# A change to a kernel

A Trainium2 kernel in raw Bass. Each change is traced through the code before it is run; then its result is given, and at the end why.

## The inputs

From the reference program:

~~~python
kernel_name = 'mk_cond_resid_d1_seqx_r2_324d77'
_drawn_inputs = setup_inputs
def setup_inputs(seed: int=0):
    np.random.seed(seed)
    _w = jnp.asarray
    def _rec_inputs():
        import jax
        import jax.numpy as jnp
        _rk = jax.random.key(seed)
        x = 7.22e-05 + 1 * jax.random.normal(jax.random.fold_in(_rk, 1), (16, 512, 1024), jnp.float32)
        _lenS = 512 - jax.random.randint(jax.random.fold_in(_rk, 7), (16,), 0, max(1, 512 // 4) + 1, jnp.int32)
        _lenS2 = 512 - jax.random.randint(jax.random.fold_in(_rk, 8), (16,), 0, max(1, 512 // 4) + 1, jnp.int32)
        cond_2048 = jax.random.bernoulli(jax.random.fold_in(_rk, 11), 0.5063, (16, 1024)).astype(jnp.float32)
        return (x, cond_2048)
    x, cond_2048 = _rec_inputs()
    def _L0_cond_setup():
        import jax, jax.numpy as jnp
        import numpy as np
        NH = 8
        NEG = -1e+30
        key = jax.random.key(seed)
        k1, k2, k3, k4 = jax.random.split(key, 4)
        B, D, T = (4, 512, 1024)
        x = jax.random.normal(k1, (B, D, T), dtype=jnp.float32)
        mask = jax.random.randint(k2, (B, T), 0, 2).astype(jnp.float32)
        lim = float(np.sqrt(6.0 / (D + D)))
        Wq = jax.random.uniform(k3, (D, D), dtype=jnp.float32, minval=-lim, maxval=lim)
        Wo = jax.random.uniform(k4, (D, D), dtype=jnp.float32, minval=-lim, maxval=lim)
        return {'x': x, 'mask': mask, 'Wq': Wq, 'Wo': Wo}
    _L0_cond_all = _L0_cond_setup()
    _L0_cond_in = {k: v for k, v in _L0_cond_all.items() if k in ('Wq', 'Wo')}
    del _L0_cond_all
    return {'x': x, 'cond_2048': cond_2048, 'L0_cond_Wq': _L0_cond_in['Wq'], 'L0_cond_Wo': _L0_cond_in['Wo']}
def setup_inputs(seed=0):
    import zlib
    import numpy as np
    out = dict(_drawn_inputs(seed))
    spreads = {}
    factors = {}
    for name, (base, spread) in spreads.items():
        noise = np.random.default_rng([zlib.crc32(name.encode()), seed]).standard_normal(out[name].shape)
        drawn = base * np.exp(spread * noise) if base else spread * noise
        out[name] = jnp.asarray(drawn.astype(out[name].dtype))
    for name, factor in factors.items():
        out[name] = (out[name] * factor).astype(out[name].dtype)
    return out
~~~

## The kernel

This version passes the check below. Parts that the changes do not touch are left out, as marked.

~~~python
from contextlib import ExitStack
import concourse.bass as bass
from concourse import mybir
P = 128
F32 = mybir.dt.float32
F32R = mybir.dt.float32r
BF16 = mybir.dt.bfloat16
F16 = mybir.dt.float16
I32 = mybir.dt.int32
ALU = mybir.AluOpType
ACT = mybir.ActivationFunctionType
AX = mybir.AxisListType
HEADS = 8
DK = 64
PAIRS = HEADS // 2
NEG = -1e30
SLOTS = 4
OPA, OPB, OPY, OPX = range(4)
class Form:
    def __init__(self, name, NT, R, T, NP, NA, split):
        self.name, self.NT, self.R, self.T = name, NT, R, T
        self.C = NT * R
        self.H = self.C // 2
        self.NTALL = -(-T // R)
        self.RL = T - R * (self.NTALL - 1)
        self.NTAIL = self.NTALL - NT
        self.NP, self.NA = NP, NA
        self.split = split
    def rows(self, k):
        return self.RL if k == self.NTALL - 1 else self.R
def misc_jobs(form, has_prev, has_next):
    NT = form.NT
    table = {(h, k): [] for h in range(HEADS) for k in range(NT)}
    steps = list(table)
    for h in range(HEADS):
        if h % 2 == 1 and (h < 7 or has_next):
            table[h, 0].append(("V", ((h + 1) // 2, 0)))
            table[h, 1].append(("V", ((h + 1) // 2, 1)))
        if h > 0 or has_prev:
            table[h, 2].append(("L", h - 1))
    for at, pair in (((0, 3), (2, 1)), ((1, 3), (3, 0)), ((2, 3), (3, 1)), ((4, 2), (4, 0)), ((4, 3), (4, 1)),
                     ((5, 3), (5, 0)), ((6, 3), (5, 1)), ((7, 3), (6, 0))):
        if at < (4, 0) or has_next:
            table[at].append(("proj", pair))
    if has_prev:
        for k, at in enumerate(out_steps(form)):
            table[at].append(("out", k))
    if has_next:
        for k in range(NT):
            table[steps[3 * NT + k + (1 if form.split else 0)]].append(("xT", k))
        table[6, 0].append(("xbar", 0))
        table[6, 1].append(("w", 0))
    for h in range(HEADS - 1 + has_next):
        table[h, 0].append(("mT", h + 1))
    for jobs in table.values():
        assert all(name not in TWO_PARTS for name, _ in jobs[:-2])
    return table
TWO_PARTS = ("proj", "out", "w")
LATE = ("proj", "out", "w", "mT")
def out_steps(form):
    return [(1, 2), (1, 4), (2, 0), (2, 2), (2, 4)] if form.NT == 5 else \
        [(0, 5), (0, 5), (0, 6), (0, 6), (0, 7), (0, 7), (1, 1), (1, 3)]
def pool_jobs(form, has_prev, has_next):
    NT, NTAIL = form.NT, form.NTAIL
    table = {(h, k): [] for h in range(HEADS) for k in range(NT)}
    steps = list(table)
    scatters = [steps[steps.index(at) + (1 if form.split else 2)] for at in out_steps(form)]
    gathers = [max(steps[steps.index(at) + 2], (1, 4)) for at in scatters]
    if has_prev:
        for i, at in enumerate(scatters):
            table[at].append(("scatter", i))
    else:
        for i in range(NTAIL):
            table[steps[2 * NT + i]].append(("add_w_first", i))
            table[steps[3 * NT + i]].append(("scatter_tail_first", i))
    if has_next:
        for i in range(NTAIL):
            table[steps[1 + i]].append(("gather", NT + i))
            table[[(6, 3), (6, 4), (7, 0), (7, 1), (7, 2)][i]].append(("add_w", i))
            table[7, min(3 + i // 2, 4)].append(("scatter_tail", i))
        for i in range(NT):
            table[gathers[i]].append(("gather", i))
    return table
def vector_jobs(form, has_prev, has_next):
    table = {(h, k, a): [] for h in range(HEADS) for k in range(form.NT) for a in range(2)}
    for h in range(HEADS):
        if h > 0 or has_prev:
            for quarter, at in enumerate([(2, 1), (3, 0), (3, 1), (4, 0)]):
                table[(h, *at)].append(("reciprocal", quarter))
            table[h, 4, 1].append(("scale", 0))
            if not form.split:
                table[h, 4, 1].append(("scale", 1))
        if form.split and (h > 1 or has_prev):
            table[h, 0, 0].append(("scale", 1))
            table[h, 1, 1].append(("ctx_low", 0))
    if has_next:
        table[(3, 0, 0) if form.split else (2, 3, 1)].append(("masks", 0))
        table[(3, 0, 1) if form.split else (2, 4, 1)].append(("zero_masked", 0))
        steps = [(h, *at) for h in (4, 5) for at in ((0, 1), (1, 0), (1, 1), (2, 0), (3, 0))]
        for i in range(1, form.NTALL):
            table[steps[i - 1]].append(("sum_tokens", i))
    return table
def front_jobs(form):
    return ([("xT", k, -1) for k in range(form.NT)] + [("proj", (0, 0), 0), ("proj", (0, 1), 0)]
            + [("V", (0, 0), 0), ("V", (0, 1), 0), ("proj", (1, 0), 0), ("proj", (1, 1), 0)]
            + [("proj", (2, 0), 0), ("mT", 0, 0), ("xbar", 0, -1), ("w", 0, -1)])
def tail_jobs(form):
    return [("L", -1, 0)] + [("out", k, 0) for k in range(form.NT)]
def with_banks(form):
    def give(jobs, start, two_back):
        out = []
        for i, (name, arg, back) in enumerate(jobs):
            out.append((name, arg, (start + i) % 2, two_back[-2]))
            two_back = [two_back[-1], (name, arg, back)]
        return out, two_back
    def give_table(table, start, two_back):
        steps = list(table)
        flat, two_back = give([(*job, 0) for at in steps for job in table[at]], start, two_back)
        flat = iter(flat)
        return {at: [next(flat) for _ in table[at]] for at in steps}, two_back
    def one_later(two_back):
        return [(name, arg, back - 1) for name, arg, back in two_back]
    def count(table):
        return sum(map(len, table.values()))
    tables = [misc_jobs(form, False, True), misc_jobs(form, True, True), misc_jobs(form, True, False)]
    assert count(tables[1]) % 2 == 0
    front, end = give(front_jobs(form), 0, [None, None])
    at = len(front)
    first, end = give_table(tables[0], at, end)
    at += count(tables[0])
    mid, same_end = give_table(tables[1], at, one_later(end))
    assert same_end == end
    last, end = give_table(tables[2], at, one_later(end))
    tail, _ = give(tail_jobs(form), at + count(tables[2]), one_later(end))
    return front, first, mid, last, tail
def at_least(eng, sem, value):
    if not isinstance(value, int) or value > 0:
        eng.wait_ge(sem, value)
def wait_alone(eng, sem, value, passed):
    if not isinstance(value, int) or value > 0:
        eng.wait_ge(sem, value)
        eng.sem_inc(passed, 1)
def attention_kernel(nc, x_rows, mask_t, wq, wqT, woT, out_rows, B, T, D):
    KD = D // P
    TT = T // P
    forms = [Form("small", 5, 108, T, 4, 2, True), Form("middle", 5, 116, T, 4, 2, True),
             Form("full", 8, 128, T, 2, 1, False)]
    SCALE = float(DK) ** -0.5
    with ExitStack() as ctx:
        def sb(name, shape, dt, stack=ctx):
            return stack.enter_context(nc.sbuf_tensor(name, shape, dt))
        def psum(name, shape, dt):
            return ctx.enter_context(nc.psum_tensor(name, shape, dt))
        def sem(name):
            return ctx.enter_context(nc.semaphore(name))
        ST = [psum(f"scores{i}", [P, 512], F32) for i in range(3)]
        MX = [psum(f"max_scores{i}", [P, 512], F32) for i in range(2)]
        CT = psum("ctx_psum", [P, 512], F32)
        MB = [psum(f"misc{i}", [P, 512], F32) for i in range(2)]
        G = sb("G", [P, KD, D], F32)
# ... lines 161 to 186 left out
        wlo_done = sem("wlo_done")
        pacc_step, idx_copied, tail_added = sem("pacc_step"), sem("idx_copied"), sem("tail_added")
        sp_passed, pool_passed = sem("sp_passed"), sem("pool_passed")
        dup = [sem(f"dup{i}") for i in range(SLOTS)]
        mrow_put = [sem(f"mrow_put{i}") for i in range(2)]
        gathered = [sem(f"gathered{i}") for i in range(TT)]
        scattered = [sem(f"scattered{i}") for i in range(TT)]
        gathered_tail = sem("gathered_tail")
        scattered_tail = [sem(f"scattered_tail{i}") for i in range(2)]
        start = ExitStack()
# ... lines 197 to 207 left out
            def keep(name, shape, dt, stack=own, t=t, f=f):
                t[name] = sb(f"{f.name}_{name}", shape, dt, stack)
# ... lines 210 to 265 left out
        plans = [with_banks(f) for f in forms]
        def run_batches(eng, form, plan, batch, tail):
            front, first, mid, last, tail_plan = plan
            batch(0, 0, first, False, True)
            batch(1, 1, mid, True, True)
            with eng.Fori(2, B - 2, 2) as b:
                batch(b, 0, mid, True, True)
                batch(b + 1, 1, mid, True, True)
            batch(B - 2, 0, mid, True, True)
            batch(B - 1, 1, last, True, False)
            tail(tail_plan)
        def ctx_chunk(f, pair, par):
            return KD if f.split and pair == 0 and par == 1 else pair
        def fitting_form(eng, body):
            eng.wait_ge(pos_done, 2)
            n = eng.value_load(n_max_i[0:1, 0:1], min_val=0, max_val=T)
            with eng.If(n <= forms[0].C):
                body(forms[0], tensors[0], plans[0])
            with eng.Else():
                with eng.If(n <= forms[1].C):
                    body(forms[1], tensors[1], plans[1])
                with eng.Else():
                    body(forms[2], tensors[2], plans[2])
        @block.sync
        def _(sp):
# ... lines 291 to 293 left out
            def body(f, t, plan):
                NT, R = f.NT, f.R
                def copy_operands(s, h):
                    slot, r0, stage = h % SLOTS, DK * (h % 2), (h // 2) % 2
                    hi = t["H"][r0:r0 + DK, stage, :]
                    lo = t["L"][r0:r0 + DK, stage, :]
                    wait_alone(sp, lo_done, s - h % 2 + 2, sp_passed)
                    wait_alone(sp, s_ready, 2 * NT * (s - SLOTS + 1), sp_passed)
                    for op, half, src in ((OPA, 0, hi), (OPA, 1, lo), (OPB, 0, hi), (OPB, 1, hi), (OPY, 0, hi),
                                          (OPX, 0, lo)):
                        sp.dma_start(t["ops"][DK * half:DK * half + DK, slot, op, :].bitcast(F32),
                                     src.bitcast(F32)).then_inc(dup[slot], 16)
                def put_max_row(s, h):
                    wait_alone(sp, mrow_done, s + 1, sp_passed)
                    sp.dma_start(t["ops"][DK:DK + 1, h % SLOTS, OPX, :].bitcast(F32).rearrange("o (k r) -> o k r", r=R),
                                 t["mrow"][:, h % 2, :].bitcast(F32)).then_inc(mrow_put[h % 2], 16)
# ... lines 310 to 313 left out
                put_max_row(0, 0)
                def batch(b, par, table, has_prev, has_next):
                    for h in range(HEADS):
                        s = HEADS * b + h
                        if h < HEADS - 1 or has_next:
                            put_max_row(s + 1, h + 1)
                        if h < HEADS - 3 or has_next:
                            copy_operands(s + 3, h + 3)
# ... lines 322 to 324 left out
        def _(pool):
# ... lines 326 to 328 left out
            nc.gpsimd.memset(ones64[:], 1.0).then_inc(consts_made, 1)
            nc.gpsimd.memset(meanT[:], 1.0 / T).then_inc(consts_made, 1)
            nc.gpsimd.memset(tiny[:], 1e-30).then_inc(consts_made, 1)
            pool.wait_ge(consts_made, 6)
            nc.gpsimd.affine_select(out=ident[:], in_=ident[:], compare_op=ALU.not_equal, fill=1.0, base=0,
                                    pattern=[[-1, P]], channel_multiplier=1).then_inc(consts_made, 1)
            nc.gpsimd.affine_select(out=tri[:], in_=tri[:], compare_op=ALU.is_ge, fill=0.0, base=0,
                                    pattern=[[1, P]], channel_multiplier=-1).then_inc(consts_made, 1)
            nc.gpsimd.iota(tokid_i[:], pattern=[[P, TT], [0, B]], base=0, channel_multiplier=1).then_inc(iotas_made, 1)
            def body(f, t, plan):
                NT, R, NTALL, NTAIL = f.NT, f.R, f.NTALL, f.NTAIL
                nc.gpsimd.iota(t["tileno_i"][:], pattern=[[1, NTALL]], base=0, channel_multiplier=0).then_inc(iotas_made, 1)
                nc.gpsimd.iota(t["rowno_i"][:], pattern=[[1, R]], base=0, channel_multiplier=0).then_inc(iotas_made, 1)
                nc.gpsimd.iota(t["jidx_i"][:], pattern=[[R, NTALL]], base=0, channel_multiplier=1).then_inc(iotas_made, 1)
                nc.gpsimd.iota(t["boff_i"][:], pattern=[[T, B], [0, NTALL]], base=0, channel_multiplier=0).then_inc(iotas_made, 1)
                def copy_order(b, par, k):
                    copies = NT + (1 if NTAIL else 0)
                    if k == NT:
                        at_least(pool, scattered_tail[par], 8 * NTAIL * (b - par))
                        nc.gpsimd.tensor_copy(t["idx_cur"][:R, par, NT:], t["idx"][:R, b, NT:]).then_inc(idx_copied, 1)
                        wait_alone(pool, idx_copied, copies * b + 1, pool_passed)
                    if k < NT:
                        at_least(pool, scattered[k], 16 * (b - 1))
                        nc.gpsimd.tensor_copy(t["idx_cur"][:R, par, k:k + 1],
                                              t["idx"][:R, b, k:k + 1]).then_inc(idx_copied, 1)
                        wait_alone(pool, idx_copied, copies * b + copies - NT + k + 1, pool_passed)
                def gather(b, par, k):
                    r = f.rows(k)
                    nc.gpsimd.indirect_dma_start(
                        out=t["xg"][:r, par, k, :], out_offset=None, in_=x_rows,
                        in_offset=bass.IndirectOffsetOnAxis(ap=t["idx_cur"][:r, par, k:k + 1], axis=0),
                    ).then_inc(gathered[k] if k < NT else gathered_tail, 16)
                def scatter(par, k, done):
                    r = f.rows(k)
                    nc.gpsimd.indirect_dma_start(
                        out=out_rows, in_=t["xg"][:r, par, k, :], in_offset=None,
                        out_offset=bass.IndirectOffsetOnAxis(ap=t["idx_cur"][:r, par, k:k + 1], axis=0),
                    ).then_inc(done, 16)
                def add_w(b, par, i):
                    if i == 0:
                        at_least(pool, w_kept, b + 1)
                        at_least(pool, xsum_step, (NTALL - 1) * (b + 1))
                    r, xk = f.rows(NT + i), t["xg"][:, par, NT + i, :]
                    nc.gpsimd.tensor_tensor(xk[:r], xk[:r], t["w"][:r, par, :], ALU.add).then_inc(tail_added, 1)
                def scatter_tail(b, par, i):
                    if i == 0:
                        wait_alone(pool, tail_added, NTAIL * (b + 1), pool_passed)
                    scatter(par, NT + i, scattered_tail[par])
                def job(name, arg, b, par):
                    if name == "scatter":
                        wait_alone(pool, out_done, NT * (b - 1) + arg + 1, pool_passed)
                        scatter(1 - par, arg, scattered[arg])
                    elif name == "gather":
                        if arg <= NT:
                            copy_order(b + 1, 1 - par, arg)
                        gather(b + 1, 1 - par, arg)
                    elif name == "add_w":
                        add_w(b + 1, 1 - par, arg)
                    elif name == "scatter_tail":
                        scatter_tail(b + 1, 1 - par, arg)
                    elif name == "add_w_first":
                        add_w(b, par, arg)
                    elif name == "scatter_tail_first":
                        scatter_tail(b, par, arg)
                def add_tile(s, h, k):
                    acc, p0 = t["Pacc"][:R, h % f.NA], (NT * h + k) % f.NP
                    if k == 1:
                        at_least(pool, l_ready, s - f.NA + 1)
                        other = t["Pt"][:R, (NT * h) % f.NP]
                    else:
                        pool.wait_ge(pacc_step, (NT - 1) * s + k - 1)
                        other = acc
                    pool.wait_ge(exp_done, 2 * (NT * s + k) + 2)
                    nc.gpsimd.tensor_tensor(acc, other, t["Pt"][:R, p0], ALU.add).then_inc(pacc_step, 1)
                pool.wait_ge(idx_made, 1)
                if NTAIL:
                    copy_order(0, 0, NT)
                for k in range(NTALL):
                    if k < NT:
                        copy_order(0, 0, k)
                    gather(0, 0, k)
                if f.split:
                    for i, (w, name) in enumerate(((wqT_sb, "wqT"), (woT_sb, "woT"))):
                        pool.wait_ge(whi_done, i + 1)
                        nc.gpsimd.tensor_tensor(t[name + "_lo"][:], w[:], t[name + "_hi"][:].bitcast(F32),
                                                ALU.subtract).then_inc(wlo_done, 1)
                pool.wait_ge(idx_made, 2)
                if f.split:
                    pool.wait_ge(wlo_done, 2)
                nc.gpsimd.memset(t["ops"][DK:P, :, OPX, :].bitcast(F32), 0.0).then_inc(ops_cleared, 1)
                nc.gpsimd.memset(t["ops"][DK:P, :, OPY, :].bitcast(F32), 0.0).then_inc(ops_cleared, 1)
                pool.wait_ge(ops_cleared, 2)
                nc.gpsimd.memset(t["ops"][DK:DK + 1, :, OPY, :].bitcast(F32), 1.0).then_inc(ops_cleared, 1)
                def batch(b, par, table, has_prev, has_next):
                    jobs = pool_jobs(f, has_prev, has_next)
                    for h in range(HEADS):
                        for k in range(NT):
                            if k > 0:
                                add_tile(HEADS * b + h, h, k)
                            for name, arg in jobs[h, k]:
                                job(name, arg, b, par)
                def tail(jobs):
                    for i in range(NT):
                        pool.wait_ge(out_done, NT * (B - 1) + i + 1)
                        scatter((B - 1) % 2, i, scattered[i])
                    for i in range(NT):
                        pool.wait_ge(scattered[i], 16 * B)
                    for par in range(2):
                        at_least(pool, scattered_tail[par], 8 * NTAIL * B)
                run_batches(pool, f, plan, batch, tail)
            fitting_form(pool, body)
        @block.scalar
        def _(act):
            act.wait_ge(consts_made, 8)
            def body(f, t, plan):
                NT, R, C, H = f.NT, f.R, f.C, f.H
# ... lines 445 to 451 left out
                def job(name, arg, bank, b, par):
                    if name == "xT":
                        act.wait_ge(xT_ready, NT * (b + 1) + arg + 1)
                        at_least(act, proj_ready, 2 * PAIRS * (b + 1))
                        nc.scalar.copy(t["xcT"][:, :, R * arg:R * arg + R],
                                       MB[bank][:, 0:KD * R].rearrange("p (c r) -> p c r", c=KD)).then_inc(xT_kept, 1)
                    elif name == "xbar":
                        act.wait_ge(xbar_ready, b + 2)
                        at_least(act, w_ready, b + 1)
                        nc.scalar.copy(t["xbarT"][:].rearrange("p k n -> p (k n)"), MB[bank][:, 0:KD * P]).then_inc(xbar_kept, 1)
                    elif name == "w":
                        act.wait_ge(w_ready, b + 2)
                        at_least(act, out_done, NT * b)
                        at_least(act, tail_added, f.NTAIL * b)
                        nc.scalar.copy(t["w"][:, 1 - par, :], MB[bank][:, 0:D]).then_inc(w_kept, 1)
                    elif name == "proj":
                        g, half = arg
                        p = PAIRS * b + g
                        act.wait_ge(proj_ready, 2 * p + half + 1)
                        at_least(act, lo_done, 2 * p - 2)
                        at_least(act, dup[(2 * g) % SLOTS], 96 * (2 * b + g // 2))
                        at_least(act, dup[(2 * g + 1) % SLOTS], 96 * (2 * b + g // 2))
                        at_least(act, v_ready, 2 * p - 2)
                        cols = slice(half * H, half * H + H)
                        q = MB[bank][:, 0:H]
                        if f.split:
                            nc.scalar.copy(t["Q"][:, g % 2, cols], q).then_inc(q_kept, 1)
                            act.wait_ge(q_kept, 2 * p + half + 1)
                            q = t["Q"][:, g % 2, cols]
                        nc.scalar.copy(t["H"][:, g % 2, cols], q).then_inc(hi_done, 1)
                    elif name == "V":
                        g, part = arg
                        p = PAIRS * b + g
                        n = min(4, NT - 4 * part)
                        act.wait_ge(v_ready, 2 * p + part + 1)
                        at_least(act, pv_done, NT * (2 * p - 2))
                        nc.scalar.copy(t["V"][:R, g % 2, 4 * part:4 * part + n, :],
                                       MB[bank][:R, 0:n * P].rearrange("r (k c) -> r k c", k=n)).then_inc(v_kept, 1)
                def keep_sums(s, bank):
                    act.wait_ge(l_ready, s + 1)
                    at_least(act, ctx_done, s)
                    nc.scalar.activation(t["rsum"][:], MB[bank][:, 0:H], ACT.Identity,
                                         bias=tiny[:, 0:1]).then_inc(rsum_done, 1)
                def keep_ctx(s, h):
                    act.wait_ge(pv_done, NT * (s + 1))
                    at_least(act, ctx_done, s)
                    nc.scalar.copy(t["ctxraw"][:], CT[:, 0:H]).then_inc(ct_kept, 1)
                def ctx_high(s, h, b, par):
                    act.wait_ge(ctx_done, s + 1)
                    at_least(act, out_ready, NT * (b - 1 if h < 2 else b))
                    pr = DK * (h % 2)
                    nc.scalar.copy(t["ctxT"][pr:pr + DK, ctx_chunk(f, h // 2, par), :],
                                   t["ctx"][pr:pr + DK, :]).then_inc(ctx_hi_done, 1)
                for name, arg, bank, before in plan[0]:
                    job(name, arg, bank, 0 if name in ("proj", "V") else -1, 1)
                def batch(b, par, table, has_prev, has_next):
                    for h in range(HEADS):
                        s = HEADS * b + h
                        for k in range(NT):
                            if k == 1 and (h > 0 or has_prev):
                                keep_ctx(s - 1, h - 1)
                            n = NT * s + k
                            if h == 0 and k == 0:
                                act.wait_ge(mask_step, 3 * (b + 1))
                            at_least(act, pv_done, n - f.NP + 1)
                            ko, so = k - f.NP, s
                            while ko < 0:
                                ko, so = ko + NT, so - 1
                            at_least(act, pacc_step, (NT - 1) * so + max(ko, 1))
                            for half in range(2):
                                act.wait_ge(s_ready, 2 * n + half + 1)
                                nc.scalar.activation(t["Pt"][:R, (NT * h + k) % f.NP, half, :],
                                                     ST[(2 * (NT * h + k) + half) % 3][:R, 0:H], ACT.Exp,
                                                     bias=t["kbias"][:R, par, k:k + 1],
                                                     scale=SCALE).then_inc(exp_done, 1)
                            for name, arg, bank, before in table[h, k]:
                                if name == "L":
                                    keep_sums(s - 1, bank)
                                else:
                                    job(name, arg, bank, b, par)
                            if f.split and k == 0 and h > 1:
                                ctx_high(s - 2, h - 2, b, par)
                            elif f.split and k == 0 and has_prev:
                                ctx_high(s - 2, HEADS + h - 2, b - 1, 1 - par)
                def tail(jobs):
                    keep_ctx(HEADS * B - 1, HEADS - 1)
                    keep_sums(HEADS * B - 1, jobs[0][2])
                    if f.split:
                        ctx_high(HEADS * B - 2, HEADS - 2, B - 1, (B - 1) % 2)
                        ctx_high(HEADS * B - 1, HEADS - 1, B - 1, (B - 1) % 2)
                run_batches(act, f, plan, batch, tail)
            fitting_form(act, body)
        @block.vector
        def _(dve):
            dve.wait_ge(mask_loaded, 16)
            nc.vector.tensor_copy(mask_b[:], mask_f[:]).then_inc(mask_cast, 1)
            dve.wait_ge(iotas_made, 1)
            nc.vector.tensor_copy(tokid[:], tokid_i[:]).then_inc(pos_step, 1)
            dve.wait_ge(consts_made, 8)
            nc.vector.tensor_copy(identR[:], ident[:]).then_inc(consts_cast, 1)
            dve.wait_ge(counted, 1)
            nc.vector.tensor_copy(cnt[:].rearrange("p t b -> p (t b)"), ST[0][:, 0:TT * B]).then_inc(pos_step, 1)
            nc.vector.tensor_copy(n_all[:], ST[1][:, 0:B]).then_inc(pos_step, 1)
# ... lines 555 to 568 left out
            def body(f, t, plan):
                NT, R, C, H, NTALL = f.NT, f.R, f.C, f.H, f.NTALL
# ... lines 571 to 598 left out
                for tt in range(TT):
# ... lines 600 to 602 left out
                    if tt == 0:
                        dve.wait_ge(perm_made, 1)
                        nc.vector.tensor_tensor(t["idx"][:R, 0], ST[0][:R, 0:NTALL], t["boff"][:R, 0],
                                                ALU.add).then_inc(idx_made, 1)
                def masks(b, par):
                    n = n_all[:, bass.ds(b, 1)]
                    j = t["jidx"][:, 0:NT]
                    at_least(dve, exp_done, 2 * NT * HEADS * (b - 1))
                    at_least(dve, out_done, NT * (b - 1))
                    nc.vector.tensor_scalar(t["valid"][:, par, :], j, n, None, ALU.is_lt).then_inc(mask_step, 1)
                    nc.vector.tensor_scalar(t["inv"][:, par, :], j, n, None, ALU.is_ge).then_inc(mask_step, 1)
                    nc.vector.tensor_scalar(t["kbias"][:, par, :], j, n, NEG, ALU.is_ge, ALU.mult).then_inc(mask_step, 1)
                    dve.wait_ge(mask_step, 3 * (b + 1))
                def zero_masked(b, par, k):
                    dve.wait_ge(gathered[k], 16 * (b + 1))
                    at_least(dve, xT_ready, NT * b + k + 1 - f.NA)
                    nc.vector.tensor_scalar(t["xv"][:R, k % f.NA, :], t["xg"][:R, par, k, :], t["valid"][:R, par, k:k + 1],
                                            None, ALU.mult).then_inc(xv_done, 1)
                def sum_tokens(b, par, k):
                    acc, r = t["xsum"], f.rows(k)
                    if k == 1:
                        for i in range(NT):
                            dve.wait_ge(gathered[i], 16 * (b + 1))
                        at_least(dve, gathered_tail, 16 * f.NTAIL * (b + 1))
                        at_least(dve, xbar_ready, b)
                        other = t["xg"][:R, par, 0, :]
                    else:
                        dve.wait_ge(xsum_step, (NTALL - 1) * b + k - 1)
                        other = acc[:r]
                    nc.vector.tensor_tensor(acc[:r], other, t["xg"][:r, par, k, :], ALU.add).then_inc(xsum_step, 1)
                def reduce_max(s, h, m):
                    dve.wait_ge(mx_ready, 2 * NT * s + m + 1)
                    nc.vector.tensor_reduce(t["mxp"][:R, h % 2, m // 2, m % 2:m % 2 + 1], MX[m % 2][:R, 0:H], AX.X,
                                            ALU.max).then_inc(mx_red, 1)
                    if m == 2 * NT - 1:
                        dve.wait_ge(mx_red, 2 * NT * (s + 1))
                        at_least(dve, mT_ready, s - 1)
                        nc.vector.tensor_reduce(t["mcol"][:R, h % 2, :], t["mxp"][:R, h % 2], AX.X, ALU.max,
                                                negate=True).then_inc(mcol_done, 1)
                def job(name, arg, bank, b, par, s):
                    if name == "mT":
                        h = arg
                        dve.wait_ge(mT_ready, s + 1)
                        at_least(dve, mrow_put[h % 2], 16 * ((HEADS // 2) * b + h // 2))
                        nc.vector.tensor_copy(t["mrow"][:, h % 2, :], MB[bank][:NT, 0:R]).then_inc(mrow_done, 1)
                    elif name == "proj":
                        g, half = arg
                        p = PAIRS * b + g
                        dve.wait_ge(hi_done, 2 * p + half + 1)
                        cols = slice(half * H, half * H + H)
                        q = t["Q"][:, g % 2, cols] if f.split else MB[bank][:, 0:H]
                        nc.vector.tensor_tensor(t["L"][:, g % 2, cols], q,
                                                t["H"][:, g % 2, cols].bitcast(F32), ALU.subtract).then_inc(lo_done, 1)
                    elif name == "out":
                        finish_tile(b - 1, 1 - par, arg, bank)
                    elif name == "xT":
                        if arg + 1 < NT:
                            zero_masked(b + 1, 1 - par, arg + 1)
                    elif name == "xT_lo" and f.split:
                        dve.wait_ge(xT_kept, NT * (b + 1) + arg + 1)
                        cols = slice(R * arg, R * arg + R)
                        nc.vector.tensor_tensor(t["xcT_lo"][:, :, cols],
                                                MB[bank][:, 0:KD * R].rearrange("p (c r) -> p c r", c=KD),
                                                t["xcT"][:, :, cols].bitcast(F32), ALU.subtract).then_inc(xlo_done, 1)
                def reciprocal(s, quarter):
                    dve.wait_ge(rsum_done, s + 1)
                    cols = slice(H * quarter // 4, H * (quarter + 1) // 4)
                    nc.vector.reciprocal(t["rsum"][:, cols], t["rsum"][:, cols]).then_inc(recip_step, 1)
                def ctx_low(s, h, par):
                    dve.wait_ge(ctx_hi_done, s + 1)
                    pr, c = DK * (h % 2), ctx_chunk(f, h // 2, par)
                    nc.vector.tensor_tensor(t["ctxT_lo"][pr:pr + DK, c, :], t["ctx"][pr:pr + DK, :],
                                            t["ctxT"][pr:pr + DK, c, :].bitcast(F32),
                                            ALU.subtract).then_inc(ctx_lo_done, 1)
                def scale(s, h, b, par, half):
# ... lines 678 to 688 left out
                    if half == 1:
                        last.then_inc(ctx_done, 1)
                def alone(name, arg, b, par, h):
                    if name == "reciprocal":
                        reciprocal(HEADS * b + h, arg)
                    elif name == "scale":
                        if h < 0:
                            scale(HEADS * b + h, HEADS + h, b - 1, 1 - par, arg)
                        else:
                            scale(HEADS * b + h, h, b, par, arg)
                    elif name == "ctx_low":
                        ctx_low(HEADS * b + h, h % HEADS, par if h >= 0 else 1 - par)
                    elif name == "masks":
                        masks(b + 1, 1 - par)
                    elif name == "zero_masked":
                        zero_masked(b + 1, 1 - par, arg)
                    elif name == "sum_tokens":
                        sum_tokens(b + 1, 1 - par, arg)
                def finish_tile(b, par, k, bank):
                    xk = t["xg"][:R, par, k, :]
                    dve.wait_ge(out_ready, NT * b + k + 1)
                    dve.wait_ge(w_kept, b + 1)
                    at_least(dve, out_done, NT * b + k)
                    nc.vector.scalar_tensor_tensor(out=t["xsum"][:R], in0=MB[bank][:R, 0:D],
                                                   scalar=t["valid"][:R, par, k:k + 1], in1=xk, op0=ALU.mult,
                                                   op1=ALU.add).then_inc(out_step, 1)
                    dve.wait_ge(out_step, NT * b + k + 1)
                    nc.vector.scalar_tensor_tensor(out=xk, in0=t["w"][:R, par, :], scalar=t["inv"][:R, par, k:k + 1],
                                                   in1=t["xsum"][:R], op0=ALU.mult, op1=ALU.add).then_inc(out_done, 1)
                masks(0, 0)
                zero_masked(0, 0, 0)
                dve.wait_ge(perm_made, B)
# ... lines 721 to 724 left out
                for name, arg, bank, before in plan[0]:
# ... lines 726 to 731 left out
                    if name == "mT":
                        for m in range(2 * NT):
                            reduce_max(1, 1, m)
                    if name == "proj" and arg[0] < 2:
                        first = 1 + (2 * arg[0] + arg[1]) * quarter
                        for k in range(first, min(first + quarter, NTALL)):
                            sum_tokens(0, 0, k)
                def batch(b, par, table, has_prev, has_next):
                    extras = vector_jobs(f, has_prev, has_next)
                    late = []
                    for h in range(HEADS):
                        s = HEADS * b + h
                        for k in range(NT):
                            for a in range(2):
                                if h < HEADS - 2 or has_next:
                                    reduce_max(s + 2, h + 2, 2 * k + a)
                                due = [j for j in table[h, k] if j[0] not in LATE] if a == 1 else late
                                for name, arg, bank, before in due:
                                    job(name, arg, bank, b, par, s + 1 if name == "mT" else s - 1)
                                if a == 1:
                                    late = [("xT_lo" if j[0] == "xT" else j[0], *j[1:]) for j in table[h, k]
                                            if j[0] in LATE or j[0] == "xT"]
                                for name, arg in extras[h, k, a]:
                                    alone(name, arg, b, par, h - 1 if k > 1 else h - 2)
                    assert not late
                def tail(jobs):
                    if f.split:
                        alone("scale", 1, B, B % 2, -2)
                        alone("ctx_low", 0, B, B % 2, -2)
                    for name, arg, bank, before in jobs:
                        job(name, arg, bank, B, B % 2, HEADS * B - 1)
                        if name == "L":
                            for quarter in range(4):
                                alone("reciprocal", quarter, B, B % 2, -1)
                            for half in range(2):
                                alone("scale", half, B, B % 2, -1)
                            if f.split:
                                alone("ctx_low", 0, B, B % 2, -1)
                run_batches(dve, f, plan, batch, tail)
            fitting_form(dve, body)
        @block.tensor
        def _(pe):
            pe.wait_ge(consts_made, 8)
            pe.wait_ge(mask_cast, 1)
# ... lines 776 to 782 left out
            def body(f, t, plan):
                NT, R, C, H, NTALL = f.NT, f.R, f.C, f.H, f.NTALL
                def order(b, bank, col):
                    for tt in range(TT):
                        last = nc.tensor.matmul(bank[:R, col], t["hot_row"][:, tt, b, :], t["hot_tile"][:, tt, b, :],
                                                start=(tt == 0), stop=(tt == TT - 1))
                    last.then_inc(perm_made, 1)
# ... lines 790 to 804 left out
                def tile_cols(i):
                    return slice(R * i, R * i + R)
                def half_cols(i):
                    return slice(H * i, H * i + H)
                def pair_cols(i):
                    return slice(P * i, P * i + P)
                def max_scores(s, s4, h, m):
                    ops = t["ops"][:, h % SLOTS]
                    if m == 0:
                        pe.wait_ge(dup[h % SLOTS], 96 * (s4 + 1))
                    at_least(pe, mx_red, 2 * NT * s + m - 1)
                    nc.tensor.matmul(MX[m % 2][:R, 0:H], ops[:, OPA, tile_cols(m // 2)], ops[:, OPB, half_cols(m % 2)],
                                     start=True, stop=True).then_inc(mx_ready, 1)
                def scores(s, s2, h, k):
# ... lines 819 to 822 left out
                    for half in range(2):
                        u = 2 * (NT * h + k) + half
                        banks.append(ST[u % 3])
                        last_user = u - 3 if u >= 3 else next(v for v in range(-1, -4, -1) if (count + v - u) % 3 == 0)
                        at_least(pe, exp_done, 2 * NT * (s - h) + last_user + 1)
# ... lines 828 to 832 left out
                def times_values(s, p, h, k):
                    if k == 0:
                        at_least(pe, ct_kept, s)
                        at_least(pe, v_kept, 2 * p + 2)
                    for half in range(2):
                        pe.wait_ge(exp_done, 2 * (NT * s + k) + half + 1)
                        last = nc.tensor.matmul(CT[DK * half:DK * half + DK, 0:H],
                                                t["V"][:R, (h // 2) % 2, k, DK * (h % 2):DK * (h % 2) + DK],
                                                t["Pt"][:R, (NT * h + k) % f.NP, half, :],
                                                start=(k == 0), stop=(k == NT - 1))
                    last.then_inc(pv_done, 1)
                def bank_left(name, arg, b):
                    if name == "xT":
                        at_least(pe, xlo_done if f.split else xT_kept, NT * (b + 1) + arg + 1)
                    elif name == "xbar":
                        at_least(pe, xbar_kept, b + 2)
                    elif name == "w":
# ... lines 850 to 860 left out
                def product(out, left, left_whole, left_at, right, right_whole, right_at, c):
                    if not f.split:
                        return nc.tensor.matmul(out, left_whole[left_at], right_whole[right_at],
                                                start=(c == 0), stop=(c == KD - 1))
                    lefts = [t[n] for n in ((left + "_hi", left + "_lo") if left == "wqT" else (left, left + "_lo"))]
                    rights = [t[n] for n in ((right + "_hi", right + "_lo") if right == "woT" else (right, right + "_lo"))]
                    for i, (a, z) in enumerate(((0, 0), (0, 1), (1, 0))):
                        last = nc.tensor.matmul(out, lefts[a][left_at], rights[z][right_at],
                                                start=(c == 0 and i == 0), stop=(c == KD - 1 and i == 2))
                    return last
                def job(name, arg, bank, before, b, par, s, chunks=range(KD)):
                    mb = MB[bank]
                    if before and chunks[0] == 0:
                        bank_left(before[0], before[1], b + before[2])
                    if name == "xT":
# ... lines 876 to 879 left out
                        last.then_inc(xT_ready, 1)
                    elif name == "xbar":
                        pe.wait_ge(xsum_step, (NTALL - 1) * (b + 2))
                        for c in range(KD):
# ... lines 884 to 903 left out
                    elif name == "V":
                        g, part = arg
                        pe.wait_ge(q_kept if f.split else lo_done, 2 * (PAIRS * b + g) + 2)
                        for i in range(min(4, NT - 4 * part)):
                            cols = tile_cols(4 * part + i)
                            if f.split:
# ... lines 910 to 936 left out
                for (name, arg, bank, before), (_, _, b) in zip(plan[0], front_jobs(f)):
                    if before:
                        bank_left(*before)
                    if name == "mT":
                        for m in range(2 * NT):
                            max_scores(0, 0, 0, m)
                    if name == "xbar":
                        for m in range(2 * NT):
                            max_scores(1, 0, 1, m)
                    job(name, arg, bank, None, b, b % 2, 0)
                def misc(jobs, b, par, s, part):
                    for name, arg, bank, before in jobs:
                        sj = s + 1 if name == "mT" else s - 1
                        if name in TWO_PARTS:
                            job(name, arg, bank, before, b, par, sj, range(KD // 2 * part, KD // 2 * (part + 1)))
                        elif part == (name in ("xT", "mT")):
                            job(name, arg, bank, before, b, par, sj)
                def batch(b, par, table, has_prev, has_next):
                    for h in range(HEADS):
                        s = HEADS * b + h
                        for k in range(NT):
# ... lines 958 to 966 left out
                            elif h > 0:
                                times_values(s - 1, PAIRS * b + (h - 1) // 2, h - 1, NT - 1)
                            elif has_prev:
                                times_values(s - 1, PAIRS * b - 1, HEADS - 1, NT - 1)
                            misc(table[h, k], b, par, s, 1)
                def tail(jobs):
                    times_values(HEADS * B - 1, PAIRS * B - 1, HEADS - 1, NT - 1)
                    for name, arg, bank, before in jobs:
                        job(name, arg, bank, before, B, B % 2, HEADS * B - 1)
                run_batches(pe, f, plan, batch, tail)
            fitting_form(pe, body)
def kernel(x, cond_2048, L0_cond_Wq, L0_cond_Wo):
# ... lines 979 to 982 left out
    B, D, T = x.shape
# ... lines 984 to 993 left out
    ins = [nc.dram_tensor(n, a.shape, F32, kind="ExternalInput").ap() for n, a in arrays.items()]
    out = nc.dram_tensor("out_rows", (B * T, D), F32, kind="ExternalOutput").ap()
    attention_kernel(nc, *ins, out, B, T, D)
    got = run_bass_kernel_spmd(nc, [arrays], core_ids=[0]).results[0]["out_rows"]
    return np.ascontiguousarray(got.reshape(B, T, D).transpose(0, 2, 1))
~~~

## The check

Each version is built for the chip and then run in the instruction-level simulator with its race detector on. The run must end, and the outputs must be finite and agree with the reference within bounds. A version can fail by a data race, a semaphore race, a deadlock, NaN or inf, wrong values, a read of memory that it has not written, or a refusal by the build. The simulator fills memory that was never written with NaN and refuses most reads of bytes that still belong to an earlier tile.

## Change 1, to the kernel above

~~~diff
--- before.py
+++ after.py
@@ -38,18 +38,18 @@
             table[h, 1].append(("V", ((h + 1) // 2, 1)))
         if h > 0 or has_prev:
             table[h, 2].append(("L", h - 1))
+    if has_prev:
+        for k, at in enumerate(out_steps(form)):
+            table[at].append(("out", k))
     for at, pair in (((0, 3), (2, 1)), ((1, 3), (3, 0)), ((2, 3), (3, 1)), ((4, 2), (4, 0)), ((4, 3), (4, 1)),
                      ((5, 3), (5, 0)), ((6, 3), (5, 1)), ((7, 3), (6, 0))):
         if at < (4, 0) or has_next:
             table[at].append(("proj", pair))
-    if has_prev:
-        for k, at in enumerate(out_steps(form)):
-            table[at].append(("out", k))
     if has_next:
         for k in range(NT):
             table[steps[3 * NT + k + (1 if form.split else 0)]].append(("xT", k))
-        table[6, 0].append(("xbar", 0))
-        table[6, 1].append(("w", 0))
+        table[7, 0].append(("xbar", 0))
+        table[7, 1].append(("w", 0))
     for h in range(HEADS - 1 + has_next):
         table[h, 0].append(("mT", h + 1))
     for jobs in table.values():
@@ -58,7 +58,7 @@
 TWO_PARTS = ("proj", "out", "w")
 LATE = ("proj", "out", "w", "mT")
 def out_steps(form):
-    return [(1, 2), (1, 4), (2, 0), (2, 2), (2, 4)] if form.NT == 5 else \
+    return [(1, 2), (1, 4), (2, 0), (2, 2), (2, 3)] if form.NT == 5 else \
         [(0, 5), (0, 5), (0, 6), (0, 6), (0, 7), (0, 7), (1, 1), (1, 3)]
 def pool_jobs(form, has_prev, has_next):
     NT, NTAIL = form.NT, form.NTAIL
@@ -66,18 +66,15 @@
     steps = list(table)
     scatters = [steps[steps.index(at) + (1 if form.split else 2)] for at in out_steps(form)]
     gathers = [max(steps[steps.index(at) + 2], (1, 4)) for at in scatters]
+    for i in range(NTAIL):
+        table[0, i].append(("add_w", i))
+        table[1, i].append(("scatter_tail", i))
     if has_prev:
         for i, at in enumerate(scatters):
             table[at].append(("scatter", i))
-    else:
-        for i in range(NTAIL):
-            table[steps[2 * NT + i]].append(("add_w_first", i))
-            table[steps[3 * NT + i]].append(("scatter_tail_first", i))
     if has_next:
         for i in range(NTAIL):
-            table[steps[1 + i]].append(("gather", NT + i))
-            table[[(6, 3), (6, 4), (7, 0), (7, 1), (7, 2)][i]].append(("add_w", i))
-            table[7, min(3 + i // 2, 4)].append(("scatter_tail", i))
+            table[4, i].append(("gather", NT + i))
         for i in range(NT):
             table[gathers[i]].append(("gather", i))
     return table
@@ -92,11 +89,11 @@
                 table[h, 4, 1].append(("scale", 1))
         if form.split and (h > 1 or has_prev):
             table[h, 0, 0].append(("scale", 1))
-            table[h, 1, 1].append(("ctx_low", 0))
+            table[h, 2, 0].append(("ctx_low", 0))
     if has_next:
-        table[(3, 0, 0) if form.split else (2, 3, 1)].append(("masks", 0))
+        table[(2, 4, 1) if form.split else (2, 3, 1)].append(("masks", 0))
         table[(3, 0, 1) if form.split else (2, 4, 1)].append(("zero_masked", 0))
-        steps = [(h, *at) for h in (4, 5) for at in ((0, 1), (1, 0), (1, 1), (2, 0), (3, 0))]
+        steps = [(h, *at) for h in (4, 5, 6) for at in ((0, 1), (1, 0), (1, 1))]
         for i in range(1, form.NTALL):
             table[steps[i - 1]].append(("sum_tokens", i))
     return table
@@ -383,12 +380,8 @@
                             copy_order(b + 1, 1 - par, arg)
                         gather(b + 1, 1 - par, arg)
                     elif name == "add_w":
-                        add_w(b + 1, 1 - par, arg)
+                        add_w(b, par, arg)
                     elif name == "scatter_tail":
-                        scatter_tail(b + 1, 1 - par, arg)
-                    elif name == "add_w_first":
-                        add_w(b, par, arg)
-                    elif name == "scatter_tail_first":
                         scatter_tail(b, par, arg)
                 def add_tile(s, h, k):
                     acc, p0 = t["Pacc"][:R, h % f.NA], (NT * h + k) % f.NP
@@ -529,9 +522,9 @@
                                     keep_sums(s - 1, bank)
                                 else:
                                     job(name, arg, bank, b, par)
-                            if f.split and k == 0 and h > 1:
+                            if f.split and k == 1 and h > 1:
                                 ctx_high(s - 2, h - 2, b, par)
-                            elif f.split and k == 0 and has_prev:
+                            elif f.split and k == 1 and has_prev:
                                 ctx_high(s - 2, HEADS + h - 2, b - 1, 1 - par)
                 def tail(jobs):
                     keep_ctx(HEADS * B - 1, HEADS - 1)
@@ -623,12 +616,13 @@
                     if k == 1:
                         for i in range(NT):
                             dve.wait_ge(gathered[i], 16 * (b + 1))
-                        at_least(dve, gathered_tail, 16 * f.NTAIL * (b + 1))
                         at_least(dve, xbar_ready, b)
                         other = t["xg"][:R, par, 0, :]
                     else:
                         dve.wait_ge(xsum_step, (NTALL - 1) * b + k - 1)
                         other = acc[:r]
+                    if k == NT:
+                        at_least(dve, gathered_tail, 16 * f.NTAIL * (b + 1))
                     nc.vector.tensor_tensor(acc[:r], other, t["xg"][:r, par, k, :], ALU.add).then_inc(xsum_step, 1)
                 def reduce_max(s, h, m):
                     dve.wait_ge(mx_ready, 2 * NT * s + m + 1)
@@ -752,7 +746,7 @@
                                     late = [("xT_lo" if j[0] == "xT" else j[0], *j[1:]) for j in table[h, k]
                                             if j[0] in LATE or j[0] == "xT"]
                                 for name, arg in extras[h, k, a]:
-                                    alone(name, arg, b, par, h - 1 if k > 1 else h - 2)
+                                    alone(name, arg, b, par, h - 1 if k > 0 and name != "ctx_low" else h - 2)
                     assert not late
                 def tail(jobs):
                     if f.split:
~~~

### Trace

1. Hunks in diff order.
- `misc_jobs`: "out" jobs are appended before "proj"; "xbar"/"w" move from head 6 to head 7. This touches the MB bank assignment.
- `out_steps`: the last entry for NT == 5 moves from (2, 4) to (2, 3).
- `pool_jobs`: add_w moves to (0, i), scatter_tail to (1, i), and the tail gather to (4, i). This touches xg tail tiles, idx_cur, w, tail_added, scattered_tail, idx_copied and gathered_tail.
- `vector_jobs`: ctx_low goes to (h, 2, 0), masks to (2, 4, 1), and the sum_tokens steps span heads 4 to 6.
- Pool `job`: add_w and scatter_tail now take b and par of the current batch.
- Scalar: ctx_high moves from k == 0 to k == 1.
- `sum_tokens`: the gathered_tail wait moves from k == 1 to k == NT.
- Vector batch: the head offset passed to `alone` changes.

2. Do the Python assertions still hold? For NT = 5, step (2, 3) holds out 4 then proj (3, 1). Step (7, 0) holds V, xbar, mT. Step (7, 1) holds V, w. Step (2, 0) holds out, mT. In every one the TWO_PARTS names lie in the last two places. In the full form, (0, 5) holds two outs and (1, 3) holds out, proj. The job count does not change, so `count(tables[1]) % 2 == 0` keeps its value. The last two jobs are L at (7, 2) and proj at (7, 3) in both the first and mid tables, so `same_end == end` holds. The builder-side assertions close.

3. Table indices. For small, NTALL = ceil(1024/108) = 10 and NTAIL = 5; for middle, ceil(1024/116) = 9 and NTAIL = 4; for full, 8 and 0. The sum_tokens steps number 3 x 3 = 9, and i runs to NTALL - 1 = 9, so index 8 is the last used. Keys (0, i), (1, i), (4, i) with i up to 4 exist when NT = 5. No key error arises.

4. Which form runs? The mask is Bernoulli 0.5063 over 1024 tokens, so a row count has mean about 518 and deviation 16. The largest of 16 rows is near 545. `forms[0].C` is 540 and `forms[1].C` is 580, so small or middle runs. Full would need a row nearly four deviations up. A form with NTAIL > 0 is therefore nearly certain.

5. Does the order of the order-copies still agree with idx_copied? In `copy_order`, `copies = NT + (1 if NTAIL else 0)` = 6. The tail copy (k == NT) increments, then waits `copies * b + 1`. A main copy increments, then waits `copies * b + copies - NT + k + 1`, which is 6b + k + 2. The formula assumes that the tail copy of batch b comes before its main copies.

6. Prologue: `copy_order(0, 0, NT)` makes the count 1 and waits 1. The loop then runs k = 0..4, with counts 2..6 and waits 2..6. All are met, and idx_copied ends at 6.

7. Batch 0 with has_next, NT = 5. out_steps are (1,2), (1,4), (2,0), (2,2), (2,3). Split scatters lie one step later: (1,3), (2,0), (2,1), (2,3), (2,4). Gathers lie two steps after those, at least (1, 4): (2,0), (2,2), (2,3), (3,0), (3,1). The tail gathers now stand at `table[4, i]`, after all five. Before the change they stood at `steps[1 + i]`, that is (0,1) to (1,0), ahead of all main gathers.

8. At (2, 0) of batch 0 Pool runs job "gather" with arg 0. `if arg <= NT` calls `copy_order(1, 1, 0)`. The wait `at_least(pool, scattered[k], 16 * (b - 1))` has value 0 and is skipped. The tensor_copy raises idx_copied from 6 to 7. Then `wait_alone(pool, idx_copied, copies * b + copies - NT + k + 1, pool_passed)` waits for 6 + 6 - 5 + 0 + 1 = 8.

9. Who could give the eighth increment? idx_copied is incremented only in the two tensor_copy lines of `copy_order`, both on Pool. The next is the copy for arg 1 at (2, 2), and the tail copy is at (4, 0). Both stand later in Pool's own instruction stream, behind the wait. The printed Pool code is complete after its first lines. So the wait for 8 never passes.

10. Does anything free it? `wait_alone` issues a plain `wait_ge` before the sem_inc, and nothing skips it for a positive value. For middle, copies is also 6, so the same 8 against 7 arises. With the full form copies = NT = 8 and the wait is 8 + k + 1, which would hold, but step 4 makes that form very unlikely.

11. Does Pool reach (2, 0) without an earlier failure? add_w at (0, 0) waits `w_kept` >= 1 and `xsum_step` >= NTALL - 1. Both are given by the front: "w" with b = -1, and sum_tokens in the vector's front. scatter_tail at (1, 0) waits `tail_added` >= NTAIL, given by five (or four) adds at (0, i). These land before the stall. The moved gathered_tail wait at `k == NT` precedes the first tail tile read, while k = 1..4 read only main tiles covered by the `gathered[i]` waits. No unordered access appears there.

12. Remaining places. `alone` gives ctx_low h - 2 by name and scale 1 at k = 0 h - 2, while reciprocals at k >= 2 keep h - 1; sum_tokens, masks and zero_masked ignore h, so the offsets agree. Masks at (2, 4, 1) follow out 4, which finishes late at (2, 4, 0), so its out_done wait is already served in stream order. The "w" wait `tail_added >= NTAIL * b` covers Pool's last reader of w[1 - par], add_w of batch b - 1. The PE side of bank reuse lies partly in left-out lines of `bank_left` and `batch`.

13. After the stall Pool adds no more Pacc tiles. Scalar waits on pacc_step before overwriting Pt, so exp_done stops, then the scores, and every engine drains into a wait.

14. Weighing: the certain fault is Pool's self-wait for idx_copied = 8 with 7 available, in batch 0, on every schedule of the small or middle form. No earlier race was found in printed lines. The forecast is a hang.

Verdict before the run: it deadlocks (chance of passing: 2 in 100).

### Result

The version deadlocked.

~~~text
DeadlockException: Deadlock detected!
simulate(): machine quiescent with 12 timeline(s) still parked — deadlock:
  Core 0: PL waits for an instruction of its own.
  The program has branches, so an instruction said to be still to come may never run.
  Core 0: PL is stuck at I-2329 (EventSemaphore, just before kernel.py:354): idx_copied (Sem154) is 7 and must be >= 8. PL I-2339 (TensorCopy, kernel.py:349) would add 1, but comes 7 instructions after this wait, on the same engine; 112 more instructions would add to it.
  Core 0: SP is stuck at I-134 (EventSemaphore, just before kernel.py:305): mrow_done (Sem140) is 4 and must be >= 5. DVE I-21062 (TensorCopy, kernel.py:641) would add 1, but comes 5 instructions after I-21054, where DVE is stuck; 139 more instructions would add to it.
  Core 0: ACT is stuck at I-8885 (EventSemaphore, just before kernel.py:516): pacc_step (Sem153) is 8 and must be >= 9. PL I-2335 (TensorTensor, kernel.py:395) would add 1, but comes 4 instructions after I-2329, where PL is stuck; 711 more instructions would add to it.
  Core 0: PE is stuck at I-32340 (Matmult, kernel.py:822): exp_done (Sem128) is 28 and must be >= 29. ACT I-8886 (Activation, kernel.py:516) woul
~~~

## Trying a fix

Steps 5, 8 and 9 found this: PL at I-2329 needs idx_copied (Sem154) 8 and has 7, its supplier I-2339 standing later on PL. A repair can number copies main first, tail last, in prologue and batches alike, keeping the moved tail gathers; reordering the prologue permits one formula.

~~~diff
--- before.py
+++ after.py
@@ -344,10 +344,10 @@
                         at_least(pool, scattered_tail[par], 8 * NTAIL * (b - par))
                         nc.gpsimd.tensor_copy(t["idx_cur"][:R, par, NT:], t["idx"][:R, b, NT:]).then_inc(idx_copied, 1)
-                        wait_alone(pool, idx_copied, copies * b + 1, pool_passed)
+                        wait_alone(pool, idx_copied, copies * b + k + 1, pool_passed)
                     if k < NT:
                         at_least(pool, scattered[k], 16 * (b - 1))
                         nc.gpsimd.tensor_copy(t["idx_cur"][:R, par, k:k + 1],
                                               t["idx"][:R, b, k:k + 1]).then_inc(idx_copied, 1)
-                        wait_alone(pool, idx_copied, copies * b + copies - NT + k + 1, pool_passed)
+                        wait_alone(pool, idx_copied, copies * b + k + 1, pool_passed)
                 def gather(b, par, k):
                     r = f.rows(k)
@@ -395,8 +395,6 @@
                     nc.gpsimd.tensor_tensor(acc, other, t["Pt"][:R, p0], ALU.add).then_inc(pacc_step, 1)
                 pool.wait_ge(idx_made, 1)
-                if NTAIL:
-                    copy_order(0, 0, NT)
                 for k in range(NTALL):
-                    if k < NT:
+                    if k <= NT:
                         copy_order(0, 0, k)
                     gather(0, 0, k)
~~~

Small and middle make six copies per batch: main waits become 6b + 1 to 6b + 5 and the tail wait 6b + 6, each matching its own increment. The full form has no tile NT and keeps 8b + k + 1. The prologue still copies each index before its gather. The remaining risk is a second fault in the moved ctx_high, output or xbar work, whose PE waits are partly left out; the printed orders look sound. Chance of passing: 82 in 100.

The patched version passed the check.

The run confirms the diagnosis and ends with correct outputs; the patched version was not run on a chip. The patch cures the fault and keeps every move of change 1. It gives up only the prologue's lead of the tail index copy, which now follows main gathers 0 to `NT - 1`. The new numbering is one repair and not the only one: a semaphore of its own for the tail index copy would also free the main waits from the order of the two kinds of copy. No other wait on `idx_copied` needs mending. The forecast's doubt about left-out PE waits did not come true, though no moved hunk was tested alone.

## Why change 1 failed

A wait that is meant for one particular increment of a running count presumes the order in which the counted increments are issued. In `copy_order`, the main copy's term `copies - NT` counts the tail copy of the same batch as already made. Before the change `steps[1 + i]` kept that order in the loop, as the prologue did. A chip would hang too: the code makes Pool wait on its own later instruction, and the Trainium skill's page "Debugging Trainium Hangs" names an unsatisfiable semaphore wait as a usual cause.

The trace in hindsight. Steps 5 to 9 decided it, and they hold. Step 4 estimated the form from the mask statistics; the stuck `pacc_step` of 8, two heads of `NT - 1` = 4, fits `NT` = 5. Step 11 leaned on left-out lines of the vector front, and the first result settles that Pool got past add_w and scatter_tail in batch 0. Step 12 left part of the PE bank reuse in `bank_left` and `batch` open; the patched version keeps those moves and passes the check.

To carry over. When a change moves one of several operations that increment a shared counting semaphore, recompute every wait constant against the new issue order, in the prologue as well as the loop.
